# A change to a kernel

A Trainium2 kernel in raw Bass. Each change is traced through the code before it is run; then its result is given, and at the end why.

## The inputs

From the reference program:

~~~python
kernel_name = 'mk_xattn_ffn_d1_seqx_r4_7cec41'
~~~

The reference program's inputs, by name, type and shape:

~~~text
x: float32 [32, 256, 256]
ctx_1024: float32 [32, 77, 256]
mask_BxS2_bk0: bool [32, 77]
L0_xattn_ln_x_g: float32 [256]
L0_xattn_ln_x_b: float32 [256]
L0_xattn_ln_l_g: float32 [256]
L0_xattn_ln_l_b: float32 [256]
L0_xattn_q_gamma: float32 [64]
L0_xattn_k_gamma: float32 [64]
L0_xattn_W_q: float32 [256, 256]
L0_xattn_W_kv: float32 [256, 512]
L0_xattn_W_out: float32 [256, 256]
L0_xattn_b_out: float32 [256]
L0_ffn_gate_weight: float32 [8, 256]
L0_ffn_gate_bias: float32 [8]
L0_ffn_up_weights: float32 [8, 128, 256]
L0_ffn_down_weights: float32 [8, 256, 128]
L0_ffn_shared_up_weight: float32 [512, 256]
L0_ffn_shared_down_weight: float32 [256, 512]
~~~

## The kernel

This version passes the check below. Parts that the changes do not touch are left out, as marked.

~~~python
from contextlib import ExitStack
import concourse.bass as bass
from concourse import mybir
F32 = mybir.dt.float32
F32R = mybir.dt.float32r
U8 = mybir.dt.uint8
ALU = mybir.AluOpType
ACT = mybir.ActivationFunctionType
AX_X = mybir.AxisListType.X
LN_EPS = 1e-5
RMS_EPS = 1e-8
MASKED = 3.0e38
ROUTED_SCALE = 2.5
DMA = 16
def build(nc, x, ctx_in, mask, g_x, b_x, g_l, b_l, q_gamma, k_gamma, w_q, w_kv, w_out, b_out,
          gate_t, gate_bias, up_t, down_t, out):
    B, S, D = x.shape
    C = ctx_in.shape[1]
    P = 128
    DH = q_gamma.shape[0]
    H = D // DH
    T = S // P
    FT = D // P
    KEYS = S + C
    CH = 3
    KC = KEYS // CH
    KPAD = KEYS + KEYS % 2
    E = gate_t.shape[1]
    F = up_t.shape[1] // P
    FS = F - E
    PAIRS = F // 2
    SP_PAIRS = FS // 2
    U = T * H
    G = E // 4
    assert KC * CH == KEYS and KC <= P and D == 256 and S == 256 and 2 * DH == P and FS == 4
    ACC = 1 + 2 * E
    with ExitStack() as stack:
        def sb(name, shape, dt=F32):
            return stack.enter_context(nc.sbuf_tensor(name, shape, dt))
        def sem(name):
            return stack.enter_context(nc.semaphore(name))
        ident = sb("ident", [P, P])
        head_sel = sb("head_sel", [P, 2])
        lower = sb("lower", [P, E, E])
# ... lines 45 to 49 left out
        gam_qk = sb("gam_qk", [P, 1])
        bout_row = sb("bout_row", [P, D])
        gbias = sb("gbias", [P, E])
# ... lines 53 to 73 left out
        q_hi, q_lo = sb("q_hi", [P, FT, S], F32R), sb("q_lo", [P, FT, S], F32R)
        q_sq = sb("q_sq", [P, FT, S])
        q_norm = sb("q_norm", [P, U])
        q_scale = sb("q_scale", [P, U])
        k_sq = sb("k_sq", [KC, CH, D])
        k_sum = sb("k_sum", [KC, CH * H])
        k_norm = sb("k_norm", [KC, CH * H])
        k_scale = sb("k_scale", [KC, CH * H])
        k_rms = sb("k_rms", [KC, CH, D])
        v_sb = sb("v_sb", [KC, CH, D])
        k_hi, k_lo = sb("k_hi", [P, FT, KPAD], F32R), sb("k_lo", [P, FT, KPAD], F32R)
# ... lines 85 to 100 left out
        x2_hi, x2_lo = sb("x2_hi", [P, FT, S], F32R), sb("x2_lo", [P, FT, S], F32R)
        exp_neg = sb("exp_neg", [P, T, E])
        sig_den = sb("sig_den", [P, T, E])
        score = sb("score", [P, T, E])
        biased = sb("biased", [P, T, E])
        pair_hi = sb("pair_hi", [P, T * G, 2])
        pair_lo = sb("pair_lo", [P, T * G, 2])
        top1 = sb("top1", [P, T * G])
        mid_a = sb("mid_a", [P, T * G])
        mid_b = sb("mid_b", [P, T * G])
        top2 = sb("top2", [P, T * G])
        group_sum = sb("group_sum", [P, T, G])
        group_sel = sb("group_sel", [P, T, G])
        in_group = sb("in_group", [P, T, E])
        above = sb("above", [P, T, E, E])
        tied = sb("tied", [P, T, E, E])
        tied_low = sb("tied_low", [P, T, E, E])
        beats = sb("beats", [P, T, E, E])
        rank = sb("rank", [P, T, E])
        picked = sb("picked", [P, T, E])
        pick_sum = sb("pick_sum", [P, T])
        pick_eps = sb("pick_eps", [P, T])
        pick_inv = sb("pick_inv", [P, T])
        route_w = sb("route_w", [P, T, E])
# ... lines 125 to 131 left out
        attn_ps = stack.enter_context(nc.psum_tensor("attn_ps", [P, 4, 512], F32))
        up_ps = stack.enter_context(nc.psum_tensor("up_ps", [P, 2, 512], F32))
        down_ps = stack.enter_context(nc.psum_tensor("down_ps", [P, 2, 512], F32))
# ... lines 135 to 141 left out
        lnt_ps, q_ps, kv_ps, qn_ps, kt_ps = sem("lnt_ps"), sem("q_ps"), sem("kv_ps"), sem("qn_ps"), sem("kt_ps")
        score_ps, pt_ps, pv_ps = sem("score_ps"), sem("pt_ps"), sem("pv_ps")
        at_ps, out_ps, x2t_ps, logit_ps = sem("at_ps"), sem("out_ps"), sem("x2t_ps"), sem("logit_ps")
        up_done, down_done = sem("up_done"), sem("down_done")
        ln_full_done = sem("ln_full_done")
        q_hi_done, q_sq_done = sem("q_hi_done"), sem("q_sq_done")
        k_sq_done, v_done, k_hi_done = sem("k_sq_done"), sem("v_done"), sem("k_hi_done")
        prob_done, pt_done = sem("prob_done"), sem("pt_done")
        at_hi_done, x2_hi_done, exp_neg_done = sem("at_hi_done"), sem("x2_hi_done"), sem("exp_neg_done")
        relu_done, relu2_done = sem("relu_done"), sem("relu2_done")
        ln1_step, var1_done, x_hat_done, mask_done = sem("ln1_step"), sem("var1_done"), sem("x_hat_done"), sem("mask_done")
        ln_hi_done, q_lo_done, q_norm_done = sem("ln_hi_done"), sem("q_lo_done"), sem("q_norm_done")
        k_sum_done, k_norm_done, k_rms_done, k_lo_done = sem("k_sum_done"), sem("k_norm_done"), sem("k_rms_done"), sem("k_lo_done")
        masked_done, neg_max_done = sem("masked_done"), sem("neg_max_done")
        row_inv_done, attn_done, at_lo_done, x1_done = sem("row_inv_done"), sem("attn_done"), sem("at_lo_done"), sem("x1_done")
        ln2_step, var2_done, x2_hat_done, x2_lo_done = sem("ln2_step"), sem("var2_done"), sem("x2_hat_done"), sem("x2_lo_done")
# ... lines 158 to 163 stand in the diff
        block = stack.enter_context(nc.Block())
        def steps(eng, step):
# ... lines 166 to 200 left out
        def _(pe):
            def split_product(out_ap, stationary, moving, first, last):
                (s_hi, s_lo), (m_hi, m_lo) = stationary, moving
                nc.tensor.matmul(out_ap, s_hi, m_hi, start=first, stop=False)
                nc.tensor.matmul(out_ap, s_hi, m_lo, start=False, stop=False)
                return nc.tensor.matmul(out_ap, s_lo, m_hi, start=False, stop=last)
            def transpose_ln(b, first):
                pe.wait_ge(x_hat_done, b + 1)
                for ft in range(FT):
                    if not first:
                        pe.wait_ge(pt_done, b * U - (2 if ft == 0 else 1))
                    for t in range(T):
# ... lines 213 to 232 stand in the diff
                                         (w_hi[:, k, D:3 * D], w_lo[:, k, D:3 * D]), k == 0, k == FT - 1)
# ... lines 234 to 250 stand in the diff
                        last = nc.tensor.transpose(attn_ps[:, ft, c * KC:(c + 1) * KC],
                                                   k_rms[:, c, ft * P:(ft + 1) * P], ident[0:KC, 0:KC])
                    last.then_inc(kt_ps, 1)
            def scores(b, u):
# ... lines 255 to 264 left out
            def transpose_probs(b, u):
# ... lines 266 to 270 left out
                for c in range(CH):
                    last = nc.tensor.transpose(attn_ps[0:KC, (u + 2) % 3, c * P:(c + 1) * P],
                                               probs[:, u, c * KC:(c + 1) * KC], ident[:])
# ... lines 274 to 281 stand in the diff
                for c in range(CH):
                    last = nc.tensor.matmul(attn_ps[:, 3, u * DH:(u + 1) * DH],
# ... lines 284 to 286 left out
            def transpose_attn(b):
                pe.wait_ge(attn_done, b + 1)
                pe.wait_ge(pt_done, b * U + U)
                for t in range(T):
                    for ft in range(FT):
                        last = nc.tensor.transpose(attn_ps[:, 0, ft * S + t * P:ft * S + (t + 1) * P],
                                                   attn[:, t * H + 2 * ft:t * H + 2 * ft + 2, :], ident[:])
                last.then_inc(at_ps, 1)
            def project_out(b):
                pe.wait_ge(at_hi_done, b + 1)
                pe.wait_ge(at_lo_done, b + 1)
                for t in range(T):
                    for k in range(FT):
                        cols = slice(t * P, (t + 1) * P)
# ... lines 301 to 310 stand in the diff
                                                   x2_hat[:, t, ft * P:(ft + 1) * P], ident[:])
                last.then_inc(x2t_ps, 1)
            def router(b):
                pe.wait_ge(x2_hi_done, b + 1)
                pe.wait_ge(x2_lo_done, b + 1)
                for t in range(T):
                    for k in range(FT):
                        cols = slice(t * P, (t + 1) * P)
                        last = split_product(attn_ps[:, 3, t * E:(t + 1) * E], (x2_hi[:, k, cols], x2_lo[:, k, cols]),
                                             (gate_hi[:, k, :], gate_lo[:, k, :]), k == 0, k == FT - 1)
                last.then_inc(logit_ps, 1)
# ... lines 322 to 327 stand in the diff
                    for k in range(FT):
                        cols = slice((2 * p + j) * P, (2 * p + j + 1) * P)
                        last = split_product(up_ps[:, p % 2, j * S:(j + 1) * S], (up_hi[:, k, cols], up_lo[:, k, cols]),
                                             (x2_hi[:, k, :], x2_lo[:, k, :]), k == 0, k == FT - 1)
                last.then_inc(up_done, 1)
            def hidden(f, t):
                cols = slice((f % 2) * S + t * P, (f % 2) * S + (t + 1) * P)
                slot = (f // 2) % HID_RING
                return hid_hi[:, slot, cols], hid_lo[:, slot, cols]
            def down_shared(b, t, first):
                if t == 0:
                    pe.wait_ge(hid_hi_done, b * PAIRS + SP_PAIRS)
                    pe.wait_ge(hid_lo_done, b * PAIRS + SP_PAIRS)
                    if not first:
                        pe.wait_ge(acc_done, b * ACC)
                for f in range(FS):
                    last = split_product(down_ps[:, 0, t * D:(t + 1) * D], hidden(f, t),
# ... lines 345 to 352 stand in the diff
                    pe.wait_ge(acc_done, b * ACC + 2 * e - 1)
                elif not first:
                    pe.wait_ge(acc_done, b * ACC - 2)
# ... lines 356 to 359 left out
            def step(b, experts, following):
                first = isinstance(b, int) and b == 0
                f, f_first = (b - 1, isinstance(b, int) and b == 1)
                def ffn(what, n):
                    if experts:
                        if what == "up":
                            up(f, n, f_first)
                        elif what == "shared":
                            down_shared(f, n, f_first)
# ... lines 369 to 427 stand in the diff
            down_expert(B - 1, 3, False)
            up(B - 1, 5, False)
            for e in range(4, E):
                down_expert(B - 1, e, False)
        @block.scalar
        def _(act):
            def split_hi(n, dst, src):
                nc.scalar.activation(dst, src, ACT.Copy).then_inc(w_hi_done, 1)
            def ln_full(b, first):
# ... lines 437 to 444 left out
                last.then_inc(ln_full_done, 1)
            def q_out(b, first):
                act.wait_ge(q_ps, b + 1)
# ... lines 448 to 462 stand in the diff
                    act.wait_ge(kt_ps, b * FT + ft + 1)
                    if not first:
                        act.wait_ge(score_ps, b * U)
                    nc.scalar.activation(k_hi[:, ft, 0:KEYS], attn_ps[:, ft, 0:KEYS], ACT.Copy,
                                         scale=gam_qk[:]).then_inc(k_hi_done, 1)
            def softmax(b, u, first):
                act.wait_ge(neg_max_done, b * T + u // H + 1)
                if not first:
                    act.wait_ge(pt_ps, b * U - U + u + 1)
                    act.wait_ge(row_inv_done, b)
                nc.scalar.activation(probs[:, u, :], masked[:, u, :], ACT.Exp, bias=neg_max[:, u:u + 1],
                                     scale=q_scale[:, u:u + 1], accum_out=row_sum[:, u:u + 1]).then_inc(prob_done, 1)
            def pt_out(b, u, first):
                act.wait_ge(pt_ps, b * U + u + 1)
                if not first or u >= PT_RING:
                    act.wait_ge(pv_ps, b * U + u + 1 - PT_RING)
                nc.scalar.activation(probs_t[:, u % PT_RING, :], attn_ps[0:KC, (u + 2) % 3, 0:CH * P],
                                     ACT.Copy).then_inc(pt_done, 1)
            def attn_high(b, first):
# ... lines 482 to 484 left out
                nc.scalar.activation(at_hi[:], attn_ps[:, 0, :].rearrange("p (f s) -> p f s", f=FT),
                                     ACT.Copy).then_inc(at_hi_done, 1)
            def x2_high(b, first):
# ... lines 488 to 494 stand in the diff
                act.wait_ge(logit_ps, b + 1)
                if not first:
                    act.wait_ge(router_step, (b - 1) * ROUTER_STEPS + 1)
                nc.scalar.activation(exp_neg[:], attn_ps[:, 3, 0:T * E].rearrange("p (t e) -> p t e", t=T),
                                     ACT.Exp, scale=-1.0).then_inc(exp_neg_done, 1)
            def hidden(b, p, first):
                act.wait_ge(up_done, b * PAIRS + p + 1)
                nc.scalar.activation(relu_sb[:, p % 2, :], up_ps[:, p % 2, :], ACT.Relu).then_inc(relu_done, 1)
                act.wait_ge(relu_done, b * PAIRS + p + 1)
                if not first or p >= 2:
                    act.wait_ge(hid_hi_done, b * PAIRS + p - 1)
                    act.wait_ge(hid_lo_done, b * PAIRS + p - 1)
                nc.scalar.activation(relu2[:, p % 2, :], relu_sb[:, p % 2, :], ACT.Square).then_inc(relu2_done, 1)
            def step(b, experts, following):
# ... lines 509 to 550 stand in the diff
            def carry():
                nc.vector.memset(carrier[:], 0.0)
            def layer_norm1(b, first):
# ... lines 554 to 583 left out
            def ln_high(b, first):
                dve.wait_ge(ln_full_done, b + 1)
                if not first:
                    dve.wait_ge(kv_ps, b * CH)
                nc.vector.tensor_copy(ln_hi[:], ln_t[:]).then_inc(ln_hi_done, 1)
# ... lines 589 to 627 stand in the diff
                    if not first:
                        dve.wait_ge(prob_done, b * U - U + u + 2)
# ... lines 630 to 634 left out
            def negate_max(b, t):
                cols = slice(t * H, (t + 1) * H)
                dve.wait_ge(masked_done, b * U + (t + 1) * H)
# ... lines 638 to 646 stand in the diff
                    dve.wait_ge(at_ps, b)
                nc.vector.tensor_tensor(attn[:], attn_ps[:, 3, :].rearrange("p (u d) -> p u d", d=DH),
                                        row_inv[:].unsqueeze(2).to_broadcast([P, U, DH]), ALU.mult).then_inc(attn_done, 1)
            def attn_low(b):
                dve.wait_ge(at_hi_done, b + 1)
                nc.vector.tensor_tensor(at_lo[:], attn_ps[:, 0, :].rearrange("p (f s) -> p f s", f=FT), at_hi[:],
                                        ALU.subtract).then_inc(at_lo_done, 1)
# ... lines 654 to 670 left out
            def normalize2(b, first):
# ... lines 672 to 674 left out
                for t in range(T):
                    last = nc.vector.tensor_scalar(x2_hat[:, t, :], x1[:, t, :], mv2[:, t, 0:1], rstd2[:, t:t + 1],
                                                   ALU.subtract, ALU.mult)
                last.then_inc(x2_hat_done, 1)
            def x2_low(b):
# ... lines 680 to 743 stand in the diff
                if p >= HID_RING or not first:
                    dve.wait_ge(down_done, b * (E + 1) + used)
                nc.vector.tensor_copy(hid_hi[:, p % HID_RING, :], relu2[:, p % 2, :]).then_inc(hid_hi_done, 1)
            def add_shared(b, first):
                dve.wait_ge(down_done, b * (E + 1) + 1)
                if not first:
                    dve.wait_ge(stored, b * DMA)
                nc.vector.tensor_tensor(acc[:], down_ps[:, 0, :].rearrange("p (t d) -> p t d", d=D), x1[:],
                                        ALU.add).then_inc(acc_done, 1)
# ... lines 753 to 763 left out
            def step(b, experts, following):
                first = isinstance(b, int) and b == 0
                f, f_first = b - 1, isinstance(b, int) and b == 1
                def high(p):
                    if experts:
                        hidden_high(f, p, f_first)
# ... lines 770 to 820 stand in the diff
                    last = nc.vector.memset(head_sel[h * DH:(h + 1) * DH, block_head:block_head + 1], float(h == block_head))
            last.then_inc(head_sel_done, 1)
            layer_norm1(0, True)
            dve.wait_ge(vectors_in, 10 * DMA)
            nc.vector.tensor_tensor(gam_qk[:], gam_q[:], gam_k[:], ALU.mult).then_inc(gamma_done, 1)
            normalize1(0, True)
            dve.wait_ge(w_hi_done, 1)
# ... lines 828 to 841 stand in the diff
            add_expert(f, 1)
            hidden_high(f, 4, False)
# ... lines 844 to 849 left out
        def _(pool):
            def inverse_root(dst, src, done):
                nc.gpsimd.tensor_tensor(dst, src, minus_half[0:src.shape[0], 0:src.shape[1]], ALU.pow).then_inc(done, 1)
# ... lines 853 to 860 left out
            def residual(b, first):
# ... lines 862 to 864 left out
                nc.gpsimd.tensor_tensor(x_res[:], x_in[:], bout_row[:].unsqueeze(1).to_broadcast([P, T, D]),
                                        ALU.add).then_inc(x_res_done, 1)
            def q_scales(b, first):
                pool.wait_ge(q_norm_done, b + 1)
# ... lines 869 to 879 stand in the diff
                    pool.wait_ge(x2_hat_done, b)
                inverse_root(rstd2[:], var2[:], rstd2_done)
# ... lines 882 to 885 left out
            def step(b, experts, following):
                first = isinstance(b, int) and b == 0
# ... lines 888 to 895 stand in the diff
                low(4)
                low(5)
                if following:
# ... lines 899 to 905 stand in the diff
            for h in range(2):
                rows = slice(h * DH, (h + 1) * DH)
# ... lines 908 to 922 left out
                                    pattern=[[-1, P]], channel_multiplier=1).then_inc(consts, 1)
            rstd_first(0, True)
# ... lines 925 to 931 stand in the diff
_INS = ["x", "ctx", "mask", "g_x", "b_x", "g_l", "b_l", "q_gamma", "k_gamma", "w_q", "w_kv", "w_out", "b_out",
# ... lines 933 to 941 left out
    up, down = np.asarray(L0_ffn_up_weights), np.asarray(L0_ffn_down_weights)
    experts, inner, dim = up.shape
# ... lines 944 to 960 left out
~~~

## The check

Each version is built for the chip and then run in the instruction-level simulator with its race detector on. The run must end, and the outputs must be finite and agree with the reference within bounds. A version can fail by a data race, a semaphore race, a deadlock, NaN or inf, wrong values, a read of memory that it has not written, or a refusal by the build. The simulator fills memory that was never written with NaN and refuses most reads of bytes that still belong to an earlier tile. The race detector takes semaphore waits and drains, with what follows from them, as order. Queue order serves between TensorE's matmuls and transposes, except in the row-tile case below; on another engine it does not order a compute instruction's write after an earlier compute instruction's read, whatever the distance. It also counts as data races, when nothing orders them, two engines on one PSUM bank and 32-partition quadrant, reads included; two matmuls from different row tiles of one tiling mode into one bank and quadrant; and two Pool instructions in which different Q7 cores both read or both write the same 16 partitions, the cores being counted from each operand's start partition. A wait on an engine's compute instruction covers its earlier compute instructions. Most reads of SBUF or PSUM bytes last written under another tensor's name are refused, padding included.

## Change 1, to the kernel above

~~~diff
--- before.py
+++ after.py
@@ -158,6 +158,7 @@
         router_step, hid_hi_done, acc_done = sem("router_step"), sem("hid_hi_done"), sem("acc_done")
         rstd1_done, ln_lo_done, x_res_done = sem("rstd1_done"), sem("ln_lo_done"), sem("x_res_done")
         q_scale_done, k_scale_done, rstd2_done, hid_lo_done = sem("q_scale_done"), sem("k_scale_done"), sem("rstd2_done"), sem("hid_lo_done")
+        PARTS = (slice(1, 3), slice(0, 1))
         LN1_STEPS = 2 * (T + 1)
         LN2_STEPS = 2 * T
         ROUTER_STEPS = 23
@@ -213,20 +214,22 @@
                         nc.tensor.transpose(attn_ps[:, 1 + ft, t * P:(t + 1) * P], x_hat[:, t, ft * P:(ft + 1) * P], ident[:])
                     nc.tensor.transpose(attn_ps[:, 1 + ft, S:KEYS], c_hat[:, ft * P:(ft + 1) * P],
                                         ident[0:C, 0:C]).then_inc(lnt_ps, 1)
-            def project_q(b):
-                pe.wait_ge(ln_hi_done, b + 1)
-                pe.wait_ge(ln_lo_done, b + 1)
+            def project_q(b, experts):
+                if not (isinstance(b, int) and b == 0):
+                    pe.wait_ge(q_norm_done, b)
+                if experts:
+                    pe.wait_ge(acc_done, (b - 2) * ACC + ACC - 2)
                 for ft in range(FT):
                     for k in range(FT):
                         cols = slice(ft * P, (ft + 1) * P)
-                        last = split_product(attn_ps[:, 0, ft * S:(ft + 1) * S],
+                        last = split_product(down_ps[:, 1, ft * S:(ft + 1) * S],
                                              (w_hi[:, k, cols], w_lo[:, k, cols]),
                                              (ln_hi[:, k, 0:S], ln_lo[:, k, 0:S]), k == 0, k == FT - 1)
                 last.then_inc(q_ps, 1)
             def project_kv(b, c):
-                if c == 0:
-                    pe.wait_ge(q_sq_done, b + 1)
-                    pe.wait_ge(q_lo_done, b + 1)
+                if c == 1:
+                    pe.wait_ge(ln_hi_done, b + 1)
+                    pe.wait_ge(ln_lo_done, b + 1)
                 rows = slice(c * KC, (c + 1) * KC)
                 for k in range(FT):
                     last = split_product(attn_ps[0:KC, c, :], (ln_hi[:, k, rows], ln_lo[:, k, rows]),
@@ -234,17 +237,16 @@
                 last.then_inc(kv_ps, 1)
             def sum_q_squares(b, first):
                 pe.wait_ge(q_sq_done, b + 1)
+                pe.wait_ge(q_lo_done, b + 1)
                 if first:
                     pe.wait_ge(head_sel_done, 1)
-                if not first:
-                    pe.wait_ge(x1_done, b)
                 for t in range(T):
                     for ft in range(FT):
-                        last = nc.tensor.matmul(attn_ps[:, 3, t * H + 2 * ft:t * H + 2 * ft + 2],
+                        last = nc.tensor.matmul(down_ps[:, 1, t * H + 2 * ft:t * H + 2 * ft + 2],
                                                 q_sq[:, ft, t * P:(t + 1) * P], head_sel[:], start=True, stop=True)
                 last.then_inc(qn_ps, 1)
             def transpose_k(b):
-                pe.wait_ge(k_rms_done, b + 1)
+                pe.wait_ge(k_rms_done, b * CH + CH)
                 pe.wait_ge(v_done, b + 1)
                 for ft in range(FT):
                     for c in range(CH):
@@ -274,8 +276,8 @@
                 last.then_inc(pt_ps, 1)
             def probs_times_v(b, u, first):
                 if u == 0:
-                    pe.wait_ge(q_norm_done, b + 1)
                     if not first:
+                        pe.wait_ge(x2_lo_done, b)
                         pe.wait_ge(exp_neg_done, b)
                 pe.wait_ge(pt_done, b * U + u + 1)
                 h = u % H
@@ -301,10 +303,8 @@
                         last = split_product(attn_ps[:, 3, t * D:(t + 1) * D], (at_hi[:, k, cols], at_lo[:, k, cols]),
                                              (w_hi[:, k, 3 * D:4 * D], w_lo[:, k, 3 * D:4 * D]), k == 0, k == FT - 1)
                 last.then_inc(out_ps, 1)
-            def transpose_x2(b, following):
+            def transpose_x2(b):
                 pe.wait_ge(x2_hat_done, b + 1)
-                if following:
-                    pe.wait_ge(q_norm_done, b + 2)
                 for t in range(T):
                     for ft in range(FT):
                         last = nc.tensor.transpose(attn_ps[:, 3, ft * S + t * P:ft * S + (t + 1) * P],
@@ -322,6 +322,9 @@
             def up(b, p, first):
                 if first and p == 0:
                     pe.wait_ge(w_lo_done, 3)
+                if p == 0:
+                    pe.wait_ge(x2_hi_done, b + 1)
+                    pe.wait_ge(x2_lo_done, b + 1)
                 if p >= 2 or not first:
                     pe.wait_ge(relu_done, b * PAIRS + p - 1)
                 for j in range(2):
@@ -345,8 +348,10 @@
                                          (down_hi[:, f, :], down_lo[:, f, :]), f == 0, f == FS - 1)
                 if t == T - 1:
                     last.then_inc(down_done, 1)
-            def down_expert(b, e, first):
+            def down_expert(b, e, first, following=True):
                 f = FS + e
+                if e == 0 and following:
+                    pe.wait_ge(q_norm_done, b + 2)
                 pe.wait_ge(hid_hi_done, b * PAIRS + f // 2 + 1)
                 pe.wait_ge(hid_lo_done, b * PAIRS + f // 2 + 1)
                 if e > 0:
@@ -369,59 +374,74 @@
                         else:
                             down_expert(f, n, f_first)
                 ffn("up", 0)
+                sum_q_squares(b, first)
+                if experts:
+                    router(f)
+                transpose_k(b)
                 ffn("up", 1)
-                transpose_k(b)
                 ffn("up", 2)
-                scores(b, 0)
-                scores(b, 1)
+                for u in range(4):
+                    scores(b, u)
                 ffn("shared", 0)
-                scores(b, 2)
-                scores(b, 3)
-                ffn("shared", 1)
                 scores(b, 4)
                 scores(b, 5)
-                ffn("up", 3)
+                ffn("shared", 1)
                 scores(b, 6)
                 scores(b, 7)
+                ffn("up", 3)
+                transpose_probs(b, 0)
                 ffn("down", 0)
-                fill = [("down", 1), ("up", 4), ("down", 2), ("down", 3), ("up", 5), ("down", 4), None, ("down", 5)]
-                for u in range(U):
-                    transpose_probs(b, u)
-                    if fill[u]:
-                        ffn(*fill[u])
-                    if u:
-                        probs_times_v(b, u - 1, first)
-                probs_times_v(b, U - 1, first)
+                transpose_probs(b, 1)
+                probs_times_v(b, 0, first)
+                ffn("down", 1)
+                transpose_probs(b, 2)
+                probs_times_v(b, 1, first)
+                ffn("up", 4)
+                transpose_probs(b, 3)
+                probs_times_v(b, 2, first)
+                ffn("down", 2)
+                transpose_probs(b, 4)
+                probs_times_v(b, 3, first)
+                ffn("up", 5)
+                transpose_probs(b, 5)
+                probs_times_v(b, 4, first)
+                ffn("down", 3)
+                transpose_probs(b, 6)
+                probs_times_v(b, 5, first)
+                ffn("down", 4)
+                transpose_probs(b, 7)
+                probs_times_v(b, 6, first)
                 if following:
                     transpose_ln(b + 1, False)
+                probs_times_v(b, 7, first)
+                ffn("down", 5)
+                transpose_attn(b)
                 ffn("down", 6)
-                transpose_attn(b)
                 ffn("down", 7)
                 project_out(b)
                 if following:
-                    project_q(b + 1)
                     project_kv(b + 1, 1)
-                    sum_q_squares(b + 1, False)
                     project_kv(b + 1, 2)
-                transpose_x2(b, following)
-                if following:
                     project_kv(b + 1, 0)
-                router(b)
+                transpose_x2(b)
+                if following:
+                    project_q(b + 1, experts)
             pe.wait_ge(consts, 1)
             transpose_ln(0, True)
             pe.wait_ge(w_lo_done, 1)
-            project_q(0)
             project_kv(0, 1)
-            sum_q_squares(0, True)
             project_kv(0, 2)
             project_kv(0, 0)
+            project_q(0, False)
             steps(pe, step)
-            for p in range(3):
-                up(B - 1, p, False)
+            up(B - 1, 0, False)
+            router(B - 1)
+            up(B - 1, 1, False)
+            up(B - 1, 2, False)
             for t in range(T):
                 down_shared(B - 1, t, False)
             up(B - 1, 3, False)
-            down_expert(B - 1, 0, False)
+            down_expert(B - 1, 0, False, False)
             down_expert(B - 1, 1, False)
             up(B - 1, 4, False)
             down_expert(B - 1, 2, False)
@@ -448,15 +468,18 @@
                 if not first:
                     act.wait_ge(score_ps, b * U)
                     act.wait_ge(qn_ps, b)
-                qv = attn_ps[:, 0, :].rearrange("p (f s) -> p f s", f=FT)
+                qv = down_ps[:, 1, :].rearrange("p (f s) -> p f s", f=FT)
                 nc.scalar.activation(q_hi[:], qv, ACT.Copy).then_inc(q_hi_done, 1)
                 nc.scalar.activation(q_sq[:], qv, ACT.Square).then_inc(q_sq_done, 1)
-            def kv_out(b, first):
-                act.wait_ge(kv_ps, b * CH + CH)
-                if not first:
-                    act.wait_ge(k_sum_done, b)
+            def k_squares(b, part, first):
+                act.wait_ge(kv_ps, b * CH + 2 + part)
+                if not first:
+                    act.wait_ge(k_sum_done, b * 2)
+                nc.scalar.activation(k_sq[:, PARTS[part], :], attn_ps[0:KC, PARTS[part], 0:D],
+                                     ACT.Square).then_inc(k_sq_done, 1)
+            def v_out(b, first):
+                if not first:
                     act.wait_ge(pv_ps, b * U)
-                nc.scalar.activation(k_sq[:], attn_ps[0:KC, 0:CH, 0:D], ACT.Square).then_inc(k_sq_done, 1)
                 nc.scalar.activation(v_sb[:], attn_ps[0:KC, 0:CH, D:2 * D], ACT.Copy).then_inc(v_done, 1)
             def k_high(b, first):
                 for ft in range(FT):
@@ -488,7 +511,6 @@
                 act.wait_ge(x2t_ps, b + 1)
                 if not first:
                     act.wait_ge(up_done, b * PAIRS)
-                    act.wait_ge(logit_ps, b)
                 nc.scalar.activation(x2_hi[:], attn_ps[:, 3, :].rearrange("p (f s) -> p f s", f=FT),
                                      ACT.Copy).then_inc(x2_hi_done, 1)
             def router_exp(b, first):
@@ -509,42 +531,57 @@
                 first = isinstance(b, int) and b == 0
                 f, f_first = b - 1, isinstance(b, int) and b == 1
                 ffn = (lambda p: hidden(f, p, f_first)) if experts else (lambda p: None)
-                kv_out(b, first)
                 if first:
                     act.wait_ge(up_in, DMA)
                     split_hi(1, up_hi[:], up_stage[:])
+                ffn(0)
+                if experts:
+                    router_exp(f, f_first)
+                k_high(b, first)
+                if first:
                     act.wait_ge(down_in, DMA)
                     split_hi(2, down_hi[:], down_stage[:])
-                ffn(0)
                 ffn(1)
-                k_high(b, first)
                 ffn(2)
                 for u in range(4):
                     softmax(b, u, first)
+                softmax(b, 4, first)
                 ffn(3)
-                for u in range(4, U):
-                    softmax(b, u, first)
-                for u in range(U):
+                pt_out(b, 0, first)
+                softmax(b, 5, first)
+                pt_out(b, 1, first)
+                softmax(b, 6, first)
+                softmax(b, 7, first)
+                pt_out(b, 2, first)
+                ffn(4)
+                pt_out(b, 3, first)
+                pt_out(b, 4, first)
+                ffn(5)
+                for u in range(5, U):
                     pt_out(b, u, first)
-                    if u == 2:
-                        ffn(4)
-                    if u == 5:
-                        ffn(5)
                 if following:
                     ln_full(b + 1, False)
                 attn_high(b, first)
                 if following:
+                    k_squares(b + 1, 0, False)
+                    k_squares(b + 1, 1, False)
+                x2_high(b, first)
+                if following:
+                    v_out(b + 1, False)
                     q_out(b + 1, False)
-                x2_high(b, first)
-                router_exp(b, first)
             act.wait_ge(weights_in, 4 * DMA)
             nc.scalar.activation(gate_hi[:], gate_stage[:], ACT.Copy)
             split_hi(0, w_hi[:], w_stage[:])
             act.wait_ge(vectors_in, 10 * DMA)
             ln_full(0, True)
+            k_squares(0, 0, True)
+            k_squares(0, 1, True)
+            v_out(0, True)
             q_out(0, True)
             steps(act, step)
-            for p in range(PAIRS):
+            hidden(B - 1, 0, False)
+            router_exp(B - 1, False)
+            for p in range(1, PAIRS):
                 hidden(B - 1, p, False)
         @block.vector
         def _(dve):
@@ -589,39 +626,40 @@
             def q_low(b):
                 dve.wait_ge(q_hi_done, b + 1)
                 dve.wait_ge(q_sq_done, b + 1)
-                nc.vector.tensor_tensor(q_lo[:], attn_ps[:, 0, :].rearrange("p (f s) -> p f s", f=FT), q_hi[:],
+                nc.vector.tensor_tensor(q_lo[:], down_ps[:, 1, :].rearrange("p (f s) -> p f s", f=FT), q_hi[:],
                                         ALU.subtract).then_inc(q_lo_done, 1)
             def q_norms(b, first):
                 dve.wait_ge(qn_ps, b + 1)
                 if not first:
                     dve.wait_ge(q_scale_done, b)
-                nc.vector.tensor_scalar(q_norm[:], attn_ps[:, 3, 0:U], DH * RMS_EPS * RMS_EPS, None,
+                nc.vector.tensor_scalar(q_norm[:], down_ps[:, 1, 0:U], DH * RMS_EPS * RMS_EPS, None,
                                         ALU.max).then_inc(q_norm_done, 1)
-            def k_norms(b, first):
-                dve.wait_ge(k_sq_done, b + 1)
-                nc.vector.tensor_reduce(k_sum[:], k_sq[:].rearrange("p c (h d) -> p (c h) d", d=DH), AX_X,
+            def k_norms(b, part, first):
+                cs = PARTS[part]
+                cols = slice(cs.start * H, cs.stop * H)
+                dve.wait_ge(k_sq_done, b * 2 + part + 1)
+                nc.vector.tensor_reduce(k_sum[:, cols], k_sq[:, cs, :].rearrange("p c (h d) -> p (c h) d", d=DH), AX_X,
                                         ALU.add).then_inc(k_sum_done, 1)
-                dve.wait_ge(k_sum_done, b + 1)
-                if not first:
-                    dve.wait_ge(k_scale_done, b)
-                nc.vector.tensor_scalar(k_norm[:], k_sum[:], 1.0 / DH, RMS_EPS * RMS_EPS, ALU.mult,
+                dve.wait_ge(k_sum_done, b * 2 + part + 1)
+                if not first:
+                    dve.wait_ge(k_scale_done, b * 2)
+                nc.vector.tensor_scalar(k_norm[:, cols], k_sum[:, cols], 1.0 / DH, RMS_EPS * RMS_EPS, ALU.mult,
                                         ALU.max).then_inc(k_norm_done, 1)
-            def k_normalize(b, first):
-                dve.wait_ge(k_scale_done, b + 1)
+            def k_normalize(b, part, first):
+                dve.wait_ge(k_scale_done, b * 2 + part + 1)
                 dve.wait_ge(v_done, b + 1)
                 if not first:
                     dve.wait_ge(kt_ps, b * FT)
-                for c in range(CH):
-                    last = nc.vector.tensor_tensor(
+                for c in range(PARTS[part].start, PARTS[part].stop):
+                    nc.vector.tensor_tensor(
                         k_rms[:, c, :].rearrange("p (h d) -> p h d", d=DH),
                         attn_ps[0:KC, c, 0:D].rearrange("p (h d) -> p h d", d=DH),
-                        k_scale[:, c * H:(c + 1) * H].unsqueeze(2).to_broadcast([KC, H, DH]), ALU.mult)
-                last.then_inc(k_rms_done, 1)
-            def k_low(b):
-                for ft in range(FT):
-                    dve.wait_ge(k_hi_done, b * FT + ft + 1)
-                    nc.vector.scalar_tensor_tensor(k_lo[:, ft, 0:KEYS], attn_ps[:, ft, 0:KEYS], gam_qk[:],
-                                                   k_hi[:, ft, 0:KEYS], ALU.mult, ALU.subtract).then_inc(k_lo_done, 1)
+                        k_scale[:, c * H:(c + 1) * H].unsqueeze(2).to_broadcast([KC, H, DH]),
+                        ALU.mult).then_inc(k_rms_done, 1)
+            def k_low(b, ft):
+                dve.wait_ge(k_hi_done, b * FT + ft + 1)
+                nc.vector.scalar_tensor_tensor(k_lo[:, ft, 0:KEYS], attn_ps[:, ft, 0:KEYS], gam_qk[:],
+                                               k_hi[:, ft, 0:KEYS], ALU.mult, ALU.subtract).then_inc(k_lo_done, 1)
             def mask_scores(b, u, first):
                 if u % 2 == 0:
                     dve.wait_ge(score_ps, b * U + u + 2)
@@ -638,9 +676,10 @@
                 dve.wait_ge(q_scale_done, b + 1)
                 nc.vector.scalar_tensor_tensor(neg_max[:, cols], row_max[:, cols], -1.0, q_scale[:, cols],
                                                ALU.mult, ALU.mult).then_inc(neg_max_done, 1)
-            def attn_out(b, first):
+            def invert_sums(b):
                 dve.wait_ge(prob_done, b * U + U)
                 nc.vector.reciprocal(row_inv[:], row_sum[:]).then_inc(row_inv_done, 1)
+            def attn_out(b, first):
                 dve.wait_ge(row_inv_done, b + 1)
                 dve.wait_ge(pv_ps, b * U + U)
                 if not first:
@@ -680,64 +719,70 @@
                 dve.wait_ge(x2_hi_done, b + 1)
                 nc.vector.tensor_tensor(x2_lo[:], attn_ps[:, 3, :].rearrange("p (f s) -> p f s", f=FT), x2_hi[:],
                                         ALU.subtract).then_inc(x2_lo_done, 1)
-            def route(b):
-                k = b * ROUTER_STEPS
-                n = [0]
-                def then(ins, needs=None):
-                    n[0] += 1
-                    ins.then_inc(router_step, 1)
-                def after(count):
-                    dve.wait_ge(router_step, k + count)
-                dve.wait_ge(exp_neg_done, b + 1)
-                then(nc.vector.tensor_scalar(sig_den[:], exp_neg[:], 1.0, None, ALU.add))
-                after(1)
-                then(nc.vector.reciprocal(score[:], sig_den[:]))
-                after(2)
-                then(nc.vector.tensor_tensor(biased[:], score[:], gbias[:].unsqueeze(1).to_broadcast([P, T, E]), ALU.add))
-                after(3)
+            def route(b, *levels):
+                for level in levels:
+                    route_level(b, level)
+            def route_level(b, level):
+                upto = (0, 1, 2, 3, 5, 8, 9, 10, 12, 13, 15, 16, 17, 18, 19, 20, 21, 22, 23)
                 quad = biased[:].rearrange("p t (g a c) -> p (t g) a c", a=2, c=2)
-                then(nc.vector.tensor_tensor(pair_hi[:], quad[:, :, :, 0], quad[:, :, :, 1], ALU.max))
-                then(nc.vector.tensor_tensor(pair_lo[:], quad[:, :, :, 0], quad[:, :, :, 1], ALU.min))
-                after(5)
-                then(nc.vector.tensor_tensor(top1[:], pair_hi[:, :, 0], pair_hi[:, :, 1], ALU.max))
-                then(nc.vector.tensor_tensor(mid_a[:], pair_hi[:, :, 0], pair_hi[:, :, 1], ALU.min))
-                then(nc.vector.tensor_tensor(mid_b[:], pair_lo[:, :, 0], pair_lo[:, :, 1], ALU.max))
-                after(8)
-                then(nc.vector.tensor_tensor(top2[:], mid_a[:], mid_b[:], ALU.max))
-                after(9)
-                then(nc.vector.tensor_tensor(group_sum[:].rearrange("p t g -> p (t g)"), top1[:], top2[:], ALU.add))
-                after(10)
-                then(nc.vector.tensor_tensor(group_sel[:, :, 0], group_sum[:, :, 0], group_sum[:, :, 1], ALU.is_ge))
-                then(nc.vector.tensor_tensor(group_sel[:, :, 1], group_sum[:, :, 0], group_sum[:, :, 1], ALU.is_lt))
-                after(12)
-                then(nc.vector.tensor_tensor(in_group[:].rearrange("p t (g q) -> p (t g) q", g=G),
-                                             biased[:].rearrange("p t (g q) -> p (t g) q", g=G),
-                                             group_sel[:].rearrange("p t g -> p (t g)").unsqueeze(2).to_broadcast([P, T * G, E // G]),
-                                             ALU.mult))
-                after(13)
                 other = in_group[:].unsqueeze(2).to_broadcast([P, T, E, E])
                 own = in_group[:].unsqueeze(3).to_broadcast([P, T, E, E])
-                then(nc.vector.tensor_tensor(above[:], other, own, ALU.is_gt))
-                then(nc.vector.tensor_tensor(tied[:], other, own, ALU.is_equal))
-                after(15)
-                then(nc.vector.tensor_tensor(tied_low[:], tied[:], lower[:].unsqueeze(1).to_broadcast([P, T, E, E]), ALU.mult))
-                after(16)
-                then(nc.vector.tensor_tensor(beats[:], above[:], tied_low[:], ALU.add))
-                after(17)
-                then(nc.vector.tensor_reduce(rank[:], beats[:], AX_X, ALU.add))
-                after(18)
-                then(nc.vector.scalar_tensor_tensor(picked[:], rank[:], 2.0, score[:], ALU.is_lt, ALU.mult))
-                after(19)
-                then(nc.vector.tensor_reduce(pick_sum[:], picked[:], AX_X, ALU.add))
-                after(20)
-                then(nc.vector.tensor_scalar(pick_eps[:], pick_sum[:], 1e-20, None, ALU.add))
-                after(21)
-                then(nc.vector.reciprocal(pick_inv[:], pick_eps[:]))
-                after(22)
-                then(nc.vector.scalar_tensor_tensor(route_w[:], picked[:], ROUTED_SCALE,
-                                                    pick_inv[:].unsqueeze(2).to_broadcast([P, T, E]),
-                                                    ALU.mult, ALU.mult))
-                assert n[0] == ROUTER_STEPS
+                if level == 1:
+                    dve.wait_ge(exp_neg_done, b + 1)
+                else:
+                    dve.wait_ge(router_step, b * ROUTER_STEPS + upto[level - 1])
+                if level == 1:
+                    nc.vector.tensor_scalar(sig_den[:], exp_neg[:], 1.0, None, ALU.add).then_inc(router_step, 1)
+                elif level == 2:
+                    nc.vector.reciprocal(score[:], sig_den[:]).then_inc(router_step, 1)
+                elif level == 3:
+                    nc.vector.tensor_tensor(biased[:], score[:], gbias[:].unsqueeze(1).to_broadcast([P, T, E]),
+                                            ALU.add).then_inc(router_step, 1)
+                elif level == 4:
+                    nc.vector.tensor_tensor(pair_hi[:], quad[:, :, :, 0], quad[:, :, :, 1], ALU.max).then_inc(router_step, 1)
+                    nc.vector.tensor_tensor(pair_lo[:], quad[:, :, :, 0], quad[:, :, :, 1], ALU.min).then_inc(router_step, 1)
+                elif level == 5:
+                    nc.vector.tensor_tensor(top1[:], pair_hi[:, :, 0], pair_hi[:, :, 1], ALU.max).then_inc(router_step, 1)
+                    nc.vector.tensor_tensor(mid_a[:], pair_hi[:, :, 0], pair_hi[:, :, 1], ALU.min).then_inc(router_step, 1)
+                    nc.vector.tensor_tensor(mid_b[:], pair_lo[:, :, 0], pair_lo[:, :, 1], ALU.max).then_inc(router_step, 1)
+                elif level == 6:
+                    nc.vector.tensor_tensor(top2[:], mid_a[:], mid_b[:], ALU.max).then_inc(router_step, 1)
+                elif level == 7:
+                    nc.vector.tensor_tensor(group_sum[:].rearrange("p t g -> p (t g)"), top1[:], top2[:],
+                                            ALU.add).then_inc(router_step, 1)
+                elif level == 8:
+                    nc.vector.tensor_tensor(group_sel[:, :, 0], group_sum[:, :, 0], group_sum[:, :, 1],
+                                            ALU.is_ge).then_inc(router_step, 1)
+                    nc.vector.tensor_tensor(group_sel[:, :, 1], group_sum[:, :, 0], group_sum[:, :, 1],
+                                            ALU.is_lt).then_inc(router_step, 1)
+                elif level == 9:
+                    nc.vector.tensor_tensor(in_group[:].rearrange("p t (g q) -> p (t g) q", g=G),
+                                            biased[:].rearrange("p t (g q) -> p (t g) q", g=G),
+                                            group_sel[:].rearrange("p t g -> p (t g)").unsqueeze(2)
+                                            .to_broadcast([P, T * G, E // G]), ALU.mult).then_inc(router_step, 1)
+                elif level == 10:
+                    nc.vector.tensor_tensor(above[:], other, own, ALU.is_gt).then_inc(router_step, 1)
+                    nc.vector.tensor_tensor(tied[:], other, own, ALU.is_equal).then_inc(router_step, 1)
+                elif level == 11:
+                    nc.vector.tensor_tensor(tied_low[:], tied[:], lower[:].unsqueeze(1).to_broadcast([P, T, E, E]),
+                                            ALU.mult).then_inc(router_step, 1)
+                elif level == 12:
+                    nc.vector.tensor_tensor(beats[:], above[:], tied_low[:], ALU.add).then_inc(router_step, 1)
+                elif level == 13:
+                    nc.vector.tensor_reduce(rank[:], beats[:], AX_X, ALU.add).then_inc(router_step, 1)
+                elif level == 14:
+                    nc.vector.scalar_tensor_tensor(picked[:], rank[:], 2.0, score[:], ALU.is_lt,
+                                                   ALU.mult).then_inc(router_step, 1)
+                elif level == 15:
+                    nc.vector.tensor_reduce(pick_sum[:], picked[:], AX_X, ALU.add).then_inc(router_step, 1)
+                elif level == 16:
+                    nc.vector.tensor_scalar(pick_eps[:], pick_sum[:], 1e-20, None, ALU.add).then_inc(router_step, 1)
+                elif level == 17:
+                    nc.vector.reciprocal(pick_inv[:], pick_eps[:]).then_inc(router_step, 1)
+                elif level == 18:
+                    nc.vector.scalar_tensor_tensor(route_w[:], picked[:], ROUTED_SCALE,
+                                                   pick_inv[:].unsqueeze(2).to_broadcast([P, T, E]),
+                                                   ALU.mult, ALU.mult).then_inc(router_step, 1)
             def hidden_high(b, p, first):
                 dve.wait_ge(relu2_done, b * PAIRS + p + 1)
                 used = {0: -4, 1: -2, 2: 0, 3: 1, 4: 1, 5: 3}[p]
@@ -770,51 +815,74 @@
                 def add(e):
                     if experts:
                         add_expert(f, e)
-                k_norms(b, first)
-                if experts:
-                    route(f)
-                k_normalize(b, first)
+                def routing(*levels):
+                    if experts:
+                        route(f, *levels)
+                k_normalize(b, 0, first)
+                q_low(b)
+                k_normalize(b, 1, first)
                 high(0)
-                high(1)
-                k_low(b)
-                high(2)
-                for u in range(4):
-                    mask_scores(b, u, first)
-                negate_max(b, 0)
-                if experts:
-                    add_shared(f, f_first)
-                for u in range(4, U):
-                    mask_scores(b, u, first)
-                negate_max(b, 1)
+                q_norms(b, first)
+                routing(1)
+                k_low(b, 0)
+                routing(2)
+                k_low(b, 1)
+                routing(3)
                 if first:
                     dve.wait_ge(w_hi_done, 2)
                     split_lo(up_lo[:], up_stage[:], up_hi[:])
                     dve.wait_ge(w_hi_done, 3)
                     split_lo(down_lo[:], down_stage[:], down_hi[:])
+                high(1)
+                routing(4)
+                high(2)
+                routing(5)
+                mask_scores(b, 0, first)
+                mask_scores(b, 1, first)
+                routing(6)
+                mask_scores(b, 2, first)
+                mask_scores(b, 3, first)
+                routing(7)
+                negate_max(b, 0)
+                routing(8, 9, 10)
+                mask_scores(b, 4, first)
+                mask_scores(b, 5, first)
+                routing(11, 12)
+                if experts:
+                    add_shared(f, f_first)
+                routing(13)
+                mask_scores(b, 6, first)
+                mask_scores(b, 7, first)
+                routing(14)
+                negate_max(b, 1)
+                routing(15, 16)
+                if following:
+                    layer_norm1(b + 1, False)
+                routing(17)
                 high(3)
+                routing(18)
                 add(0)
                 if following:
-                    layer_norm1(b + 1, False)
+                    normalize1(b + 1, False)
                 add(1)
                 high(4)
                 add(2)
-                if following:
-                    normalize1(b + 1, False)
+                high(5)
                 add(3)
-                high(5)
+                invert_sums(b)
                 add(4)
+                attn_out(b, first)
                 add(5)
-                attn_out(b, first)
                 if following:
                     ln_high(b + 1, False)
+                attn_low(b)
                 add(6)
-                attn_low(b)
+                layer_norm2(b, first)
                 add(7)
-                layer_norm2(b, first)
-                if following:
-                    q_low(b + 1)
-                    q_norms(b + 1, False)
                 normalize2(b, first)
+                if following:
+                    k_norms(b + 1, 0, False)
+                    k_norms(b + 1, 1, False)
                 x2_low(b)
             for h in range(2):
                 for block_head in range(2):
@@ -828,14 +896,16 @@
             nc.vector.tensor_tensor(gate_lo[:], gate_stage[:], gate_hi[:], ALU.subtract)
             split_lo(w_lo[:], w_stage[:], w_hi[:])
             ln_high(0, True)
-            q_low(0)
-            q_norms(0, True)
+            k_norms(0, 0, True)
+            k_norms(0, 1, True)
             dve.wait_ge(gamma_done, 1)
             steps(dve, step)
             f = B - 1
-            route(f)
-            for p in range(3):
-                hidden_high(f, p, False)
+            hidden_high(f, 0, False)
+            route(f, *range(1, 10))
+            hidden_high(f, 1, False)
+            route(f, *range(10, 19))
+            hidden_high(f, 2, False)
             add_shared(f, False)
             hidden_high(f, 3, False)
             add_expert(f, 0)
@@ -869,11 +939,12 @@
                 if not first:
                     pool.wait_ge(prob_done, b * U)
                 inverse_root(q_scale[:], q_norm[:], q_scale_done)
-            def k_scales(b, first):
-                pool.wait_ge(k_norm_done, b + 1)
-                if not first:
-                    pool.wait_ge(k_rms_done, b)
-                inverse_root(k_scale[:], k_norm[:], k_scale_done)
+            def k_scales(b, part, first):
+                cols = slice(PARTS[part].start * H, PARTS[part].stop * H)
+                pool.wait_ge(k_norm_done, b * 2 + part + 1)
+                if not first:
+                    pool.wait_ge(k_rms_done, b * CH)
+                inverse_root(k_scale[:, cols], k_norm[:, cols], k_scale_done)
             def rstd_second(b, first):
                 pool.wait_ge(var2_done, b + 1)
                 if not first:
@@ -888,8 +959,9 @@
                 def low(p):
                     if experts:
                         hidden_low(b - 1, p)
-                k_scales(b, first)
-                for p in range(4):
+                low(0)
+                q_scales(b, first)
+                for p in range(1, 4):
                     low(p)
                 if following:
                     rstd_first(b + 1, False)
@@ -899,7 +971,8 @@
                     ln_low(b + 1)
                 rstd_second(b, first)
                 if following:
-                    q_scales(b + 1, False)
+                    k_scales(b + 1, 0, False)
+                    k_scales(b + 1, 1, False)
                     residual(b + 1, False)
             for dst, src in ((ln_g[:, 0, :], g_l), (ln_g[:, 1, :], g_x), (ln_b[:, 0, :], b_l), (ln_b[:, 1, :], b_x)):
                 pool.dma_start(dst, src).then_inc(vectors_in, DMA)
@@ -925,7 +998,8 @@
             pool.wait_ge(vectors_in, 10 * DMA)
             residual(0, True)
             ln_low(0)
-            q_scales(0, True)
+            k_scales(0, 0, True)
+            k_scales(0, 1, True)
             steps(pool, step)
             for p in range(PAIRS):
                 hidden_low(B - 1, p)
~~~

### Trace

1. Hunks in order.
 - `PARTS` splits the kv chunks into (1,2) and (0).
 - `project_q` moves from attn_ps bank 0 to down_ps bank 1, with waits on `q_norm_done` and `acc_done`.
 - `project_kv` takes its ln waits at c==1.
 - `sum_q_squares` moves to down_ps bank 1.
 - `k_rms_done` counts 3 per step.
 - The first `probs_times_v` waits on `x2_lo_done`; `transpose_x2` loses a wait; `up` gains x2 waits; `down_expert` gains a `q_norm_done` wait.
 - The PE, Act, DVE and Pool step orders are rewritten.
 - `kv_out` splits into `k_squares` and `v_out`; the `k_norms`, `k_normalize` and `k_scales` semaphores follow.
 - `x2_high` loses `logit_ps`; `route` is cut into 18 levels; `invert_sums` is split out.

2. Sizes: D=S=256, T=2, H=4 and U=8. Two bits per `ACC = 1 + 2 * E` and six `used` entries fit E=8, F=12, PAIRS=6, ACC=17, and the down_done total is 9 per batch.

3. Does q in down_ps bank 1 meet the experts? The bank expression of `down_expert` is left out, but its waits show alternation: e=2 waits for `acc_done` 3, which is add(0). Even experts therefore sit in bank 1 and odd ones beside the shared product in bank 0. `project_q(b+1, experts)` waits `(b-1)*17+15`; at b=1 that is 15 = 1+2*7, so add(6) is complete. Expert 7 is in bank 0 and may still be read. The next expert to write bank 1 is expert 0 of f=b, in step b+1, which waits `q_norm_done >= b+2`, given by `q_norms(b+1)`. In the tail `following=False` skips a count that never comes, and `q_norms(B-1)` was already required by step B-1's expert 0 of B-2.

4. Inside bank 1: Act's copy and square, then DVE `q_low` after `q_sq_done`, then `sum_q_squares` after `q_sq_done` and `q_lo_done`, then `q_norms` after `qn_ps`. The next `project_q(b)` waits `q_norm_done >= b`. For b=0 and b=1 (no experts) nothing else has used the bank. Every pair of engines is ordered.

5. ln_hi and ln_lo are now read by `project_q` after the last kv product, while `ln_high(b+1)` waits only `kv_ps >= (b+1)*3`. Could it overwrite them early? DVE runs `attn_out(b)` first, whose `pv_ps >= b*8+8` is met by a PE matmul issued after `project_q(b)`. The Trainium skill's TensorE page states that matmuls complete in program order, so that wait covers the read. Any ln_low that subtracts ln_hi comes later still; its wait is left out.

6. kv banks. Products go 1, 2, 0, so `kv_ps` +2 means banks 1 and 2 and +3 means bank 0, matching `b * CH + 2 + part`. Banks 1 and 2 held the ln transposes, freed by `ln_hi_done`; bank 0 held the attention transpose, freed by `at_hi_done` and `at_lo_done` in `project_out`. `v_out` has no kv wait of its own, but Act already passed `kv_ps` +3 in part 1. DVE `k_normalize` waits `v_done`, so Act and DVE do not share a bank. `transpose_k` needs `k_rms_done >= 3b+3` and `v_done`.

7. k counters: k_sq, k_sum, k_norm and k_scale rise by 2 per step. For b=1, part 0: `k_squares` waits k_sum 2, `k_norms` waits k_sq 3, k_sum 3 and k_scale 2, Pool waits k_norm 3 and k_rms 3, and `k_normalize` waits k_scale 3. All agree. Writing k_sum over the older read by the k_norm op: k_sq 3 follows kv products that follow `ln_hi_done` 2, a later DVE instruction, so it is covered. Columns 4:12 and 0:4 are disjoint.

8. Bank 3: x2 transpose, x2_hi, x2_lo, then `router` after `x2_lo_done`, `router_exp`, then PV after `exp_neg_done >= b`. `project_out` follows `attn_done`; `transpose_x2` follows x2_hat, computed from x1 after that bank was read. The dropped `x1_done` and `q_norm_done` waits guarded q sums which no longer live here. Dropping `logit_ps` from `x2_high(b)` is covered by `up_done >= 6b`, as router(f) precedes up(f,1) on PE.

9. Router levels: `upto[level-1]` gives 1,2,3,5,8,9,10,12,13,15,16,17,18,19,20,21,22 for levels 2..18, equal to the removed `after` values, and 23 increments remain. route_w against the previous add(7): `x2_low` waits on x2_hi, which follows x2_hat, issued after add(7). That holds in the tail too.

10. Other reuse. `q_scales` waits `prob_done >= 8b`, after old negate and softmax reads. q_sq waits `qn_ps`. q_hi waits `score_ps`. row_inv is rewritten after `prob_done`, long after the old attn_out was signalled.

11. Deadlock, step start with b>0. PE: up0, sum_q, router, transpose_k. DVE: k_normalize 0, q_low, k_normalize 1, high(0), q_norms, routing(1), k_low. Act: ffn(0), router_exp, k_high, ffn(1). Pool: low(0), q_scales. Each wait points to something earlier in another queue: q_hi and k_scale come from the previous step's end, and router precedes transpose_k. Four scores in a row need at most masks whose own pair is already issued.

12. Middle. Act does pt_out(0) before softmax(5), so T0 must not need all eight probabilities. The waits of `transpose_probs` are left out; bank 2 held scores 5, so either a mask count or `prob_done` 5 would serve, and softmax(4) precedes pt_out(0). No fault can be read from printed lines. Then T2, pv1, up4 matches Act's pt2, ffn4; T3 and T4 precede up5, matching pt3, pt4, ffn5. `transpose_ln` takes bank 1 after pt_done 6 (u=5) and bank 2 after 7 (u=6): it sits after T7 in bank 0, and x_hat was issued by DVE after add(0).

13. Late part. down5 needs acc 9 (add(3)), before attn_out; attn_out needs pv7, before down5 on PE. down7 needs acc 13 (add(5)). DVE's layer_norm2 before add(7) needs out_ps, after down7 on PE, which needs only add(5) and the attn lows. k_norms before x2_low matches k_squares before x2_high on Act. Pool's ln_low, rstd_second, k_scales matches ln_high, layer_norm2, k_norms. high(5) needs down_done 3, before add(2)'s 4. No cycle appears.

14. First step and tail: k_high(0) comes before down_in, and DVE's `w_hi_done` 3 wait follows k_low, so both proceed. Tail: up0, router, up1 matches hidden 0, router_exp, hidden 1, and high(0), levels 1-9, high(1).

15. Weighing: no printed line yields a fault. The riskiest access is `project_q` writing down_ps bank 1 beside the experts, closed by `pe.wait_ge(acc_done, (b - 2) * ACC + ACC - 2)` and, going back, by `pe.wait_ge(q_norm_done, b + 2)`. The remaining risk is the unseen waits of `transpose_probs` against the new Act order. The forecast is a pass.

Verdict before the run: it passes the check (chance of passing: 82 in 100).

### Result

The version passed the check.

## Why change 1 passed

A near version failed with a data race:

~~~text
RaceCondition: Single-core race (core 0)
WRITE(x2_hi) without proper synchronization with prior op READ(x2_hi) which is PE instruction #181, but this WRITE is only synchronized with PE instructions through #162.
Prior Instruction I-353 :  PE Matmult out=[dt.float32@up_ps_set+256:[[1024, 128], [1, 256]]] in=[dt.float32r@x2_hi_set:[[512, 128], [1, 256]], dt.float32r@up_hi_set+128:[[3072, 128], [1, 128]]] start_tensor_calc=True stop_tensor_calc=False tile_size=(128, 128) tile_position=(0, 0) 
[cut]
~~~

From that version to this one (the hunks that bear on the fault; 5 others are left out):

~~~diff
--- before.py
+++ after.py
@@ -322,4 +323,7 @@
                 if first and p == 0:
                     pe.wait_ge(w_lo_done, 3)
+                if p == 0:
+                    pe.wait_ge(x2_hi_done, b + 1)
+                    pe.wait_ge(x2_lo_done, b + 1)
                 if p >= 2 or not first:
                     pe.wait_ge(relu_done, b * PAIRS + p - 1)
~~~

The easiest break is the moved router. The rewritten step order places `ffn("up", 0)` first, with `router(f)` after it. The router's own `pe.wait_ge(x2_hi_done, b + 1)` and `pe.wait_ge(x2_lo_done, b + 1)` therefore come too late for `up(f, 0)`, which reads the same tiles. In the kernel before the change, `router(b)` closed each step ahead of the next step's first `up`, so its waits covered that read.

The near version had no wait in its place. Its message pairs WRITE(x2_hi) with PE instruction #181, a Matmult reading `x2_hi_set` and `up_hi_set+128` and writing `up_ps_set+256`. That fits `up` with p = 0, j = 1, k = 0. The write is very likely `x2_high` of the same batch: its `up_done` wait covers only earlier batches, and the message says it was synchronized only through PE #162.

This version adds, under `if p == 0:` in `up`, both waits at `b + 1`. Act's copy and DVE's `x2_low` must finish before the first product, and the later `up` calls follow behind it on PE. The deciding rule is the check's: overlapping accesses to one buffer on two engines, at least one of them a write, need an order from semaphore waits or drains. The code gives the missing wait and the message confirms the buffer.

On a chip. No chip run of this version is shown, and a pass in the simulator leaves that open.

The trace in hindsight. The forecast was right, but the trace never tested the real risk. Step 1 lists "`up` gains x2 waits", and no later step asks what `up(f, 0)` would read without them; step 15 names `project_q` as the riskiest access instead.

Step 5, "waits only `kv_ps >= (b+1)*3`": `ln_high(b+1)` also waits `ln_full_done` at b + 2. Step 13, "which needs only add(5) and the attn lows": `down_expert` for e = 7 also waits `hid_hi_done` and `hid_lo_done` at 6 per batch, and the attention waits belong to `project_out`.

Steps 3, 5, 8 and 12 rest partly on left-out lines. The pass settles, for the simulator, the doubt over `transpose_probs` against the new Act order.

To carry over. When a block that carries waits moves later in an engine's queue, list every read that used to stand behind those waits and check that the first one now has its own.
